# A change to a kernel

A Trainium2 kernel in raw Bass. Each change is traced through the code before it is run; then its result is given, and at the end why.

## The inputs

The reference program's inputs, by name, type and shape:

~~~text
x: float32 [128, 64, 128]
ctx_1024: float32 [128, 64, 128]
mask_BxS2_bf0: bool [128, 64]
L0_xattn_Wq: float32 [128, 1024]
L0_xattn_Wk: float32 [128, 1024]
L0_xattn_Wv: float32 [128, 1024]
L0_xattn_Wo: float32 [1024, 128]
L0_xattn_bo: float32 [128]
L0_ffn_ln_g: float32 [128]
L0_ffn_ln_b: float32 [128]
L0_ffn_rW: float32 [128, 8]
L0_ffn_rb: float32 [8]
L0_ffn_W1: float32 [8, 128, 256]
L0_ffn_b1: float32 [8, 256]
L0_ffn_W2: float32 [8, 256, 128]
L0_ffn_b2: float32 [8, 128]
~~~

## The kernel

This version passes the check below. Parts that the changes do not touch are left out, as marked.

~~~python
from contextlib import ExitStack
import concourse.bass as bass
from concourse import mybir
F32 = mybir.dt.float32
F32R = mybir.dt.float32r
BF16 = mybir.dt.bfloat16
U8 = mybir.dt.uint8
I32 = mybir.dt.int32
ALU = mybir.AluOpType
ACT = mybir.ActivationFunctionType
AX_X = mybir.AxisListType.X
P = 128
LN_EPS = 1e-5
NEG = -3.3895313892515355e38
TILE = 256
PAD_TOKEN = 20000.0
RING = 5
# ... lines 18 to 25 left out
ORDER_START = ["P2"] + [f"K{i}{a}" for i in (2, 3) for a in range(4)]
# ... lines 27 to 30 left out
def unit_owner(name):
    if name[0] == "K":
        return (0, 1) if name[2] == "0" else (1, 0)
    if name[0] == "V":
        return (2, 0)
    if name[0] == "P":
        return (2, 1)
    return {"T": (1, 0), "RZ": (1, 0), "RL": (0, 1), "RX": (0, 1)}[name if name[0] == "R" else "T"]
def total(order, who=None):
    return len(order) if who is None else sum(unit_owner(name)[who] for name in order)
class Group:
    def __init__(self, order, previous, base):
        self.order, self.previous, self.base = order, previous, base
# ... lines 44 to 47 left out
    def done(self, name, who=None):
        return self.count(who, self.order.index(name) + 1)
# ... lines 50 to 53 left out
        before = self.order[n] if n >= 0 else self.previous[n]
# ... lines 55 to 58 left out
    def bank(self, name):
        return (self.phase + self.order.index(name)) % RING
def xattn_ffn_kernel(nc, x, ctx_in, mask, Wq, Wk, Wv, Wo, bo, ln_g, ln_b, rW, rb, W1, b1, W2, b2, out):
    B, S, D = x.shape
    INNER = Wq.shape[1]
    DH = 64
    H = INNER // DH
    E, _, HF = W1.shape
    FC = HF // P
    NP = B * S // P
    GP = 4
    NG = NP // GP
    TG = GP * P
    NTOK = B * S
# ... lines 73 to 83 stand in the diff
            return es.enter_context(nc.sbuf_tensor(name, shape, dt))
        def sem(name):
            return es.enter_context(nc.semaphore(name))
        xs = sb("xs", [P, NP, D])
        c_in = sb("c_in", [P, GP, D])
        z = sb("z", [P, GP, D])
        SUB = 2 * P
        zT = [sb(f"zT{i}", [P, SUB]) for i in range(2)]
# ... lines 92 to 95 left out
        Nh = sb("Nh", [P, 2, H // 2, D], F32R)
        Nl = sb("Nl", [P, 2, H // 2, D], F32R)
        kf = sb("kf", [P, H, TG])
        kfs = [kf[:, 8 * i:8 * i + 8, :].rearrange("p h t -> p (h t)").rearrange("p (h t) -> p h t", t=2 * P)
               for i in range(2)]
        vf = [sb(f"vf{i}", [P, 2, H // 2, D]) for i in range(2)]
        pr = [sb(f"pr{i}", [P, H, S]) for i in range(2)]
        pT = sb("pT", [P, H // 2, P])
        mask_b = sb("mask_b", [P, NP, S], BF16)
        B1, B2 = FC * D, FC * D + FC
        experts = sb("experts", [P, E, 2 * HF + B2 + D])
        upper_b = sb("upper_b", [P, P], BF16)
        ones_b = sb("ones_b", [P, P], BF16)
        b2_parts = sb("b2_parts", [3, E, D], BF16)
# ... lines 110 to 118 stand in the diff
        vec_rows = sb("vec_rows", [E * FC + 2, P])
        vec_cols = sb("vec_cols", [P, E * FC + 2])
        b1c = vec_cols[:, 0:E * FC]
        gc = vec_cols[:, E * FC:E * FC + 1]
        bc = vec_cols[:, E * FC + 1:E * FC + 2]
        bc_wide = sb("bc_wide", [P, P])
        b1_sum = sb("b1_sum", [P, E * FC])
        rW_g = sb("rW_g", [P, E])
        rb_sum = sb("rb_sum", [P, E])
        rank = sb("rank", [P, E])
        region = sb("region", [P, E])
        half = sb("half", [P, 2 * GP])
# ... lines 131 to 144 left out
        wgt = sb("wgt", [P, 2, NP])
# ... lines 146 to 149 left out
        wq_s = kf[:, 0:2, :]
        wk_s = kf[:, 2:4, :]
# ... lines 152 to 160 stand in the diff
        cursor = [0]
        def part(*shape):
# ... lines 163 to 165 left out
            cols = flat[:, cursor[0]:cursor[0] + n]
# ... lines 167 to 194 left out
        tile_e_i = sb("tile_e_i", [P, NT], I32)
        next_i = sb("next_i", [P, E], I32)
# ... lines 197 to 202 stand in the diff
        ring = bank[0:RING]
        s_ps = bank[5:7]
        o_ps = bank[7]
# ... lines 206 to 215 stand in the diff
        sc_ps = sem("sc_ps")
        sm_st = sem("sm_st")
# ... lines 218 to 237 left out
        fold_ps, fold_ok = sem("fold_ps"), sem("fold_ok")
# ... lines 239 to 245 left out
        b2_ok = sem("b2_ok")
# ... lines 247 to 251 left out
        stored = sem("stored")
        block = es.enter_context(nc.Block())
# ... lines 254 to 259 stand in the diff
        start = Group(ORDER_START, None, lambda who: 0)
        tail = Group(ORDER_TAIL, ORDER_LAST,
                     lambda who: after_first(who) + total(ORDER, who) * (NG - 2) + total(ORDER_LAST, who))
        def group_of(g, first=False, last=False):
            if first:
                return Group(ORDER_FIRST, ORDER_START, lambda who: total(ORDER_START, who))
            return Group(ORDER_LAST if last else ORDER, ORDER,
                         lambda who: after_first(who) + total(ORDER, who) * (g - 1))
        @block.sync
# ... lines 269 to 279 stand in the diff
            sp.wait_ge(consts, CONSTS)
            sp.dma_start(slots[E * REGION:E * REGION + TILE, :].rearrange("(j p) c -> p j c", p=P),
                         pad_rows[:, :, :]).then_inc(pad_ok, 16)
            sp.wait_ge(st_ok, 9)
            sp.dma_start(xs[:, GP:2 * GP, :], x_t[:, GP:2 * GP, :]).then_inc(ld_x, 16)
            def load_next(gr, g, last=False):
                sp.wait_ge(unit, gr.done("P0"))
                sp.dma_start(c_in[:, :, :], c_t[:, bass.ds(g * GP + GP, GP), :]).then_inc(ld_c, 16)
                if not last:
                    sp.wait_ge(st_ok, 9 * g + 18)
                    sp.dma_start(xs[:, bass.ds(g * GP + 2 * GP, GP), :],
                                 x_t[:, bass.ds(g * GP + 2 * GP, GP), :]).then_inc(ld_x, 16)
# ... lines 292 to 324 left out
            with aligned_loop(mybir.EngineType.SP, 0, NG // 4 - 1) as gg:
                for buf in range(4):
                    g = 4 * gg + buf
                    sp.wait_ge(fin, FIN * g + FIN)
                    sp.dma_start(out_t[:, bass.ds(g * GP, GP), :], xs[:, bass.ds(g * GP, GP), :]).then_inc(stored, 16)
                    load_y(g + 4, buf)
            for g in range(NG - 4, NG):
                sp.wait_ge(fin, FIN * g + FIN)
                sp.dma_start(out_t[:, g * GP:g * GP + GP, :], xs[:, g * GP:g * GP + GP, :]).then_inc(stored, 16)
            sp.wait_ge(stored, 16 * NG)
# ... lines 335 to 343 stand in the diff
            pool.memset(group_step[:, :], float(2 * TG)).then_inc(consts, 1)
            pool.memset(pad_rows[:, :, :], 0.0).then_inc(consts, 1)
            for e in range(E):
                pool.memset(rank[:, e:e + 1], float(E - e)).then_inc(consts, 1)
                pool.memset(region[:, e:e + 1], float(REGION * e)).then_inc(consts, 1)
            pool.iota(zrow[:, :, D], pattern=[[1, GP]], base=0, channel_multiplier=2 * GP,
                      allow_small_or_imprecise_dtypes=True).then_inc(consts, 1)
            pool.iota(pad_ix[:, :, :], pattern=[[TILE, DEEP], [P, TILE // P]], base=2 * NTOK, channel_multiplier=1,
# ... lines 352 to 372 stand in the diff
                pool.tensor_tensor(idle_p[:, q:q + 1], half[:, 0:1], half[:, 0:1], ALU.mult).then_inc(idle_ok, 1)
            def deviations(m, n, dev):
                wide = m["rs"].shape[1]
                pool.tensor_tensor(m["rs"][:, :], m["ve"][:, :], half[:, 0:wide], ALU.pow).then_inc(dev, 1)
            def centre(m, src, dst, mid):
                pool.tensor_tensor(dst, src, m["mv"][:, :, 0].unsqueeze(2).to_broadcast([P, GP, D]),
                                   ALU.subtract).then_inc(mid, 1)
            def scaled(rs, src, dst, done):
                pool.tensor_tensor(dst, src, rs.unsqueeze(2).to_broadcast([P, GP, D]), ALU.mult).then_inc(done, GP)
            def prep(g, transposed=None, between=None, ahead=None):
                if transposed is not None:
                    pool.wait_ge(unit, transposed)
                rows = xs[:, bass.ds(g * GP, GP), :]
# ... lines 386 to 411 left out
            def x1_base(r):
# ... lines 413 to 416 left out
                pool.tensor_tensor(xs[:, bass.ds(r * GP, GP), :], xs[:, bass.ds(r * GP, GP), :], xp[:, :, :],
                                   ALU.add).then_inc(base_ok, 1)
            def send_rows(rows, ix, first, end):
                for q in range(first, end):
                    k, t = q // GP, q % GP
                    pool.indirect_dma_start(
                        out=slots, out_offset=bass.IndirectOffsetOnAxis(ap=ix[:, k, t:t + 1], axis=0),
                        in_=rows[:, t, :], in_offset=None).then_inc(sent, 16)
            def send_at(r, gr, name, q):
                pool.wait_ge(unit, gr.done(name))
                before_scatter(r, q)
                send_rows(zrow, slot_ix, q, q + 1)
            def send(r, rows=zrow, ix=slot_ix, upto=2 * GP):
                pool.wait_ge(zn_ok, GP * r + GP)
                if not (isinstance(r, int) and r == 0):
                    pool.wait_ge(tok_ok, r)
# ... lines 433 to 441 stand in the diff
            x1_base(0)
            send(0, upto=1)
            send_at(0, group_of(1), "V33", 1)
            send_at(0, group_of(2), "P0", 2)
            prep(3, group_of(2).done("P0"), between=lambda: send_at(0, group_of(2), "V00", 3),
# ... lines 447 to 484 left out
            pool.wait_ge(att_ps, 2 * NP)
# ... lines 486 to 488 left out
            for s in range(NT):
# ... lines 490 to 492 left out
                for j in range(TJ):
                    pool.indirect_dma_start(
                        out=mixed, out_offset=bass.IndirectOffsetOnAxis(ap=ix_i[buf][:, j:j + 1], axis=0),
# ... lines 496 to 509 stand in the diff
                act.activation(zT[par][:, :], ps[:, 0:SUB], ACT.Copy).then_inc(act_ev, 1)
                act.activation(cTh[par][:, :], ps[:, SUB:2 * SUB], ACT.Copy).then_inc(act_ev, 1)
            def key_unit(gr, name):
                act.wait_ge(unit, gr.done(name))
                u = 4 * (int(name[1]) % 2) + int(name[2])
# ... lines 515 to 534 stand in the diff
            def r_exp(r):
                act.wait_ge(lg_ok, r + 1)
                act.activation(rt[:, 1], rt[:, 0], ACT.Exp).then_inc(ex_ok, 1)
            def t_unit(gr, name, n, t):
# ... lines 539 to 546 stand in the diff
                if k == 0 and not (isinstance(n, int) and n < 2):
                    act.wait_ge(att_ps, 2 * n - 2)
                par_h, q4 = k // 2, k % 2
                for b in range(2):
                    act.activation(vf[par][64 * par_h:64 * par_h + 64, b, 4 * q4:4 * q4 + 4, :],
                                   ring[gr.bank(name)][64 * b:64 * b + 64, :].rearrange("p (j n) -> p j n", n=D),
                                   ACT.Copy).then_inc(act_ev, 1)
# ... lines 554 to 556 left out
                               ACT.Exp).then_inc(exped, 1)
            def group(g, first=False, last=False):
# ... lines 559 to 569 stand in the diff
                        t_unit(gr, f"T{i}0", n - 1, 0)
                    value_unit(gr, f"V{i}0", n, par)
# ... lines 572 to 581 left out
                    if keyed:
                        key_unit(gr, f"K{i}1")
                    value_unit(gr, f"V{i}2", n, par)
                    if keyed:
                        key_unit(gr, f"K{i}2")
                    if keyed and i % 2 == 1:
                        key_unit(gr, f"K{i}3")
                    value_unit(gr, f"V{i}3", n, par)
# ... lines 590 to 598 stand in the diff
                group(g)
            group(NG - 1, last=True)
            for t in range(2):
                t_unit(tail, f"T0{t}", NP - 1, t)
            r_unit(tail)
            r_exp(NG - 1)
            def hi_part(s, deep):
# ... lines 606 to 608 left out
                act.activation(z_hi[deep], bank[deep % 2][:, 0:TILE], ACT.Copy).then_inc(ch_hi, 1)
# ... lines 610 to 637 left out
            def scale_second(g, buf):
                act.wait_ge(yl[buf], 4 * (g - buf) + 16)
                for t in range(GP):
                    act.activation(y_in[buf][:, 1, t, :], y_in[buf][:, 1, t, :], ACT.Copy,
                                   scale=wgt[:, 1, bass.ds(g * GP + t, 1)]).then_inc(ysc, 1)
# ... lines 643 to 647 left out
        def _(pe):
            def split_product(ps, lh, ll, rh, rl):
# ... lines 650 to 684 stand in the diff
                    pe.wait_ge(dve_ev if before[0] else act_ev, before[1])
            def input_unit(gr, name, g, half):
                ring_free(gr, name)
                ps = ring[gr.bank(name)]
                pe.wait_ge(z_ok, GP * g + GP)
                for t in range(2):
                    pe.transpose(ps[:, t * P:(t + 1) * P], z[:, 2 * half + t, :], ident[:, :])
                pe.wait_ge(ld_c, 16 * g + 16)
# ... lines 693 to 734 left out
            def attend(n, par):
                if not (isinstance(n, int) and n == 0):
                    pe.wait_ge(att_ok, n)
                for t in range(2):
                    for j in range(4 * t, 4 * t + 4):
                        for b in range(2):
                            last = pe.matmul(o_ps[64 * b:64 * b + 64, 0:D], pT[:, j, 64 * b:64 * b + 64],
                                             vf[par][:, b, j, :], start=(j == 0), stop=(j == H // 2 - 1),
                                             skip_group_check=True)
                    last.then_inc(att_ps, 1)
            def scores(n, i):
                par, at = i // 2, P * (i % 2)
                heads = [s_ps[hf][:, :].rearrange("p (h s) -> p h s", s=S) for hf in range(2)]
                mrow = mask_b[:, n, :].unsqueeze(1).to_broadcast([P, 8, S])
# ... lines 749 to 762 stand in the diff
                toks = slice(P * (i % 2), P * (i % 2) + P)
                heads = (slice(None), k // 2, slice(4 * (k % 2), 4 * (k % 2) + 4), slice(None))
                split_product(ring[gr.bank(name)][:, :].rearrange("p (j n) -> p j n", n=D),
                              cTh[par][:, toks], cTl[par][:, toks], Nh[heads], Nl[heads]).then_inc(unit, 1)
            def key_unit(gr, name):
                ring_free(gr, name)
                u, par = 4 * (int(name[1]) % 2) + int(name[2]), 1 - int(name[1]) // 2
                for a in range(2):
                    last = split_product(ring[gr.bank(name)][:, SUB * a:SUB * (a + 1)], Ah[:, 2 * u + a, :],
                                         Al[:, 2 * u + a, :], cTh[par][:, :], cTl[par][:, :])
                last.then_inc(unit, 1)
            def group(g, first=False, last=False):
                gr, r = group_of(g, first, last), g - 1
                kept = start if first else group_of(0, True) if isinstance(g, int) and g == 1 else group_of(g - 1)
                for i in range(GP):
                    n, par = GP * g + i, i % 2
                    if f"P{i}" in gr.order:
                        input_unit(gr, f"P{i}", g + i // 2, 1 - i // 2)
                    if first and i == 0:
# ... lines 782 to 787 stand in the diff
                    keyed = not (last and i >= 2)
# ... lines 789 to 791 left out
                    if keyed:
                        if i % 2 == 0:
                            pe.wait_ge(dve_ev, gr.done(f"P{i}", 1))
                        key_unit(gr, f"K{i}0")
# ... lines 796 to 805 left out
                    if keyed:
                        key_unit(gr, f"K{i}2")
                    if not (first and i == 0):
                        pe.wait_ge(act_ev, gr.done(f"T{i}1", 0))
# ... lines 810 to 812 left out
                    if keyed and i % 2 == 1:
                        key_unit(gr, f"K{i}3")
# ... lines 815 to 827 stand in the diff
                group(g)
            group(NG - 1, last=True)
            for t in range(2):
                t_half(tail, f"T0{t}", NP - 1, 1, t)
            pe.wait_ge(act_ev, tail.done("T01", 0))
            attend(NP - 1, 1)
# ... lines 834 to 840 left out
            last.then_inc(fold_ps, 1)
# ... lines 842 to 886 left out
        def _(dve):
            def norm_stats(src, m, done, g):
                for t in range(GP):
                    dve.bn_stats(m["st"][:, t, :], src(t)).then_inc(done, 1)
                dve.wait_ge(done, 9 * g + 4)
                dve.memset(idle[:, :], 0.0)
                for t in range(GP):
                    dve.bn_aggr(m["mv"][:, t, :], m["st"][:, t, :]).then_inc(done, 1)
                dve.wait_ge(done, 9 * g + 8)
                dve.tensor_scalar(m["ve"][:, 0:GP], m["mv"][:, :, 1], LN_EPS, None, ALU.add).then_inc(done, 1)
            def twice_normed(r):
                dve.tensor_scalar(norm[1]["ve"][:, GP:2 * GP], norm[1]["mv"][:, :, 1], 1.0 + LN_EPS, LN_EPS * LN_EPS,
                                  ALU.mult, ALU.add).then_inc(s2_ok, 1)
# ... lines 900 to 962 stand in the diff
                                  ALU.subtract).then_inc(dve_ev, 1)
            def key_unit(gr, name):
                dve.wait_ge(unit, gr.done(name))
                u, par = 4 * (int(name[1]) % 2) + int(name[2]), 1 - int(name[1]) // 2
                dve.tensor_copy(kfs[par][:, 2 * u:2 * u + 2, :],
                                ring[gr.bank(name)].rearrange("p (h t) -> p h t", h=2)).then_inc(dve_ev, 1)
            def add_attention(n):
                dve.wait_ge(att_ps, 2 * n + 2)
                dve.tensor_tensor(xs[:, n, :], o_ps[:, 0:D], xs[:, n, :], ALU.add).then_inc(att_ok, 1)
            def shift_half(n, par, t):
                hs = slice(8 * t, 8 * t + 8)
                src = s_ps[t][:, :].rearrange("p (h s) -> p h s", s=S)
                dve.wait_ge(sc_ps, 2 * n + t + 1)
                dve.reduce_max(mx[:, par, hs], src, AX_X).then_inc(sm_st, 1)
# ... lines 977 to 1060 left out
            def group(g, first=False, last=False):
                gr, r = group_of(g, first, last), g - 1
                second = isinstance(g, int) and g == 1
                kept = group_of(0, True) if second else group_of(g - 1)
                for i in range(GP):
                    n, par = GP * g + i, i % 2
                    if not (first and i < 2):
                        if i == 2:
                            dve.wait_ge(bo_ok, g + 1)
# ... lines 1070 to 1075 stand in the diff
                        twice_normed(r)
                    if i == 2 and not first and not second:
# ... lines 1078 to 1080 left out
                    if i == 3 and not first:
                        route_a(gr, r, first=second)
                    if not (first and i < 2):
                        dve.wait_ge(unit, (gr if i else kept).done(f"T{i - 1 if i else 3}1"))
                    shift_half(n, par, 0)
                    shift_half(n, par, 1)
                    if f"K{i}0" in gr.order:
                        key_unit(gr, f"K{i}0")
                    if i == 3 and not first:
# ... lines 1090 to 1108 stand in the diff
                group(g)
            group(NG - 1, last=True)
            add_attention(NP - 2)
            add_attention(NP - 1)
            dve.wait_ge(att_ok, NP)
            norm_stats(lambda t: xs[:, (NG - 1) * GP + t, :], norm[1], s1_ok, NG - 1)
            twice_normed(NG - 1)
            dve.wait_ge(r1_ok, NG)
            for t in range(GP):
                dve.tensor_scalar(zlast[:, t, 0:D], xs[:, (NG - 1) * GP + t, :], norm[1]["mv"][:, t, 0:1],
                                  norm[1]["rs"][:, GP + t:GP + t + 1], ALU.subtract, ALU.mult).then_inc(zn_ok, 1)
# ... lines 1120 to 1147 left out
            step(dve.scalar_tensor_tensor(out=tile_row, in0=tile_e, scalar=float(REGION), in1=tile_st,
                                          op0=ALU.mult, op1=ALU.add))
            step(dve.tensor_copy(tile_row_i[:, :], tile_row))
            step(dve.tensor_scalar(tile_code, tile_e, -1.0, float(E), ALU.mult, ALU.add))
# ... lines 1152 to 1154 left out
            route_b(NG - 1)
            dve.wait_ge(fold_ps, 2)
# ... lines 1157 to 1163 stand in the diff
                src = experts[:, bass.ds(e, 1), :].rearrange("p a c -> p (a c)")
                if not isinstance(s, int) or s >= DEEP:
                    dve.wait_ge(dn_ps, s - DEEP + 1)
                dve.tensor_copy(w_r[deep], src[:, 0:2 * HF]).then_inc(wc_ok, 1)
                dve.tensor_copy(w_f[deep], src[:, 2 * HF:2 * HF + B2]).then_inc(wc_ok, 1)
                dve.tensor_copy(w_b[deep][:, :], b2_parts[:, bass.ds(e, 1), :].rearrange("p a d -> p (a d)")).then_inc(
                    wc_ok, 1)
            def lo_part(s, deep):
# ... lines 1172 to 1174 left out
                dve.tensor_tensor(z_lo[deep], bank[deep % 2][:, 0:TILE], z_hi[deep].bitcast(F32),
                                  ALU.subtract).then_inc(cl_lo, 1)
# ... lines 1177 to 1183 left out
            def places(s, deep):
# ... lines 1185 to 1202 left out
            def add_experts(g, buf):
# ... lines 1204 to 1211 left out
                base = xs[:, bass.ds(g * GP, GP), :]
# ... lines 1213 to 1238 left out
~~~

## The check

Each version is built for the chip and then run in the instruction-level simulator with its race detector on. The run must end, and the outputs must be finite and agree with the reference within bounds. A version can fail by a data race, a semaphore race, a deadlock, NaN or inf, wrong values, a read of memory that it has not written, or a refusal by the build. The simulator fills memory that was never written with NaN and refuses most reads of bytes that still belong to an earlier tile.

## Change 1, to the kernel above

~~~diff
--- before.py
+++ after.py
@@ -73,11 +73,12 @@
     REGION = NTOK + TILE
     NB_MAX = NTOK // TILE
     NT = 2 * NTOK // TILE + E
+    HS = S // 2
     assert S == 64 and D == P and H == 16 and E == 8 and FC == 2 and NG == 16 and NT % 8 == 0
     x_t = x.rearrange("(n two) s d -> (two s) n d", two=2)
     c_t = ctx_in.rearrange("(n two) s d -> (two s) n d", two=2)
     out_t = out.rearrange("(n two) s d -> (two s) n d", two=2)
-    CONSTS = 9 + 2 * E + 3 + 7
+    CONSTS = 8 + 2 * E + 3 + 4
     TAB_NEXT, TAB_ALL = 1, 19
     with ExitStack() as es:
         def sb(name, shape, dt=F32):
@@ -110,9 +111,9 @@
         not_first = sb("not_first", [3, 2])
         ident = sb("ident", [P, P])
         ident_b = sb("ident_b", [P, P], BF16)
+        turned_b = sb("turned_b", [P, P], BF16)
         causal = sb("causal", [P, P])
         causal_q = sb("causal_q", [P, S])
-        sel2 = sb("sel2", [2, P], BF16)
         bo_b = sb("bo_b", [P, D])
         rb_b = sb("rb_b", [P, E])
         rW_s = sb("rW_s", [P, E])
@@ -152,9 +153,8 @@
         wv_s = kf[:, 4:6, :]
         wo_s = kf[:, 6:8, :].rearrange("p a (j n) -> p (a j) n", n=D)
         wT = kf[:, 8:14, :].rearrange("p (w a) (j n) -> p w (a j) n", w=3, n=P)
-        mask_raw = es.enter_context(nc.sbuf_tensor("mask_raw", [2, NP, S], U8))
-        mask_row = vf[0][0:2, :, :, :].rearrange("p a j n -> p (a j n)").bitcast(BF16).rearrange(
-            "p (n s) -> p n s", s=S)
+        mask_all = sb("mask_all", [P, NP, S], U8)
+        warm_b = sb("warm_b", [P, 512], BF16)
         w1_raw = vf[1][:, :, :, :].rearrange("p a j n -> p (a j n)").rearrange("p (e f) -> p e f", f=HF)
         zlast = pr[0][:, :, :].rearrange("p h s -> p (h s)")[:, 0:GP * (D + 2)].rearrange("p (t c) -> p t c", t=GP)
         flat = kf[:, :, :].rearrange("p h t -> p (h t)")
@@ -197,6 +197,7 @@
         ix_i = [sb(f"ix_i{i}", [P, TJ], I32) for i in range(DEEP)]
         pad_ix = sb("pad_ix", [P, DEEP, TJ])
         k_tile = sb("k_tile", [P, NB_MAX])
+        mask_rows = nc.dram_tensor("mask_rows", [2, NP, S], U8, kind="Internal").ap()
         slots = nc.dram_tensor("slots", [REGION * E + TILE, D + 2], F32, kind="Internal").ap()
         mixed = nc.dram_tensor("mixed", [2 * B * S + DEEP * TILE, D], F32, kind="Internal").ap()
         bank = [es.enter_context(nc.psum_tensor(f"bank{i}", [P, 512], F32)) for i in range(8)]
@@ -206,10 +207,11 @@
         ld_w = [sem(f"ld_w{i}") for i in range(4)]
         ld_c = sem("ld_c")
         ld_m, ld_v, ld_e, ld_x, ld_b = (sem(n) for n in ("ld_m", "ld_v", "ld_e", "ld_x", "ld_b"))
-        consts, pro_t, pro_tc, pro_m, pro_h, pro_l = (
-            sem(n) for n in ("consts", "pro_t", "pro_tc", "pro_m", "pro_h", "pro_l"))
-        mrow_ok, mk_ps, mk_ok, cq_ok, vec_ps, vec_ok, w1_ok = (
-            sem(n) for n in ("mrow_ok", "mk_ps", "mk_ok", "cq_ok", "vec_ps", "vec_ok", "w1_ok"))
+        consts, id_ok, pro_t, pro_ta, pro_td, pro_m, pro_h, pro_l = (
+            sem(n) for n in ("consts", "id_ok", "pro_t", "pro_ta", "pro_td", "pro_m", "pro_h", "pro_l"))
+        e1_ok = sem("e1_ok")
+        warm_ok, mk_ok, cq_ok, vec_ps, vec_ok, w1_ok = (
+            sem(n) for n in ("warm_ok", "mk_ok", "cq_ok", "vec_ps", "vec_ok", "w1_ok"))
         unit = sem("unit")
         act_ev = sem("act_ev")
         dve_ev = sem("dve_ev")
@@ -254,6 +256,10 @@
         def aligned_loop(engine, first, end):
             return nc.Fori(first, end, engines=[engine], head_slot={engine: 0})
         ROUTE = 23
+        T_BANK = (0, 1, 2, 3, 5, 6)
+        F_BANK = (4, 5, 6, 7, 7, 5, 6, 7)
+        def quarter(k):
+            return slice(4 * (k // 2 % 2), 4 * (k // 2 % 2) + 4)
         FIN = GP + 1
         def after_first(who):
             return total(ORDER_START, who) + total(ORDER_FIRST, who)
@@ -269,11 +275,11 @@
         def _(sp):
             sp.dma_start(wq_s, Wq.rearrange("d (a n) -> d a n", a=2)).then_inc(ld_w[0], 16)
             sp.dma_start(wk_s, Wk.rearrange("d (a n) -> d a n", a=2)).then_inc(ld_w[1], 16)
+            sp.dma_start(xs[:, 0:GP, :], x_t[:, 0:GP, :]).then_inc(ld_x, 16)
+            sp.dma_start(c_in[:, :, :], c_t[:, 0:GP, :]).then_inc(ld_c, 16)
             sp.dma_start(wv_s, Wv.rearrange("d (a n) -> d a n", a=2)).then_inc(ld_w[2], 16)
             sp.dma_start(wo_s, Wo.rearrange("(j p) n -> p j n", p=P)).then_inc(ld_w[3], 16)
-            sp.dma_start(xs[:, 0:GP, :], x_t[:, 0:GP, :]).then_inc(ld_x, 16)
-            sp.dma_start(c_in[:, :, :], c_t[:, 0:GP, :]).then_inc(ld_c, 16)
-            sp.dma_start(w1_raw, W1.rearrange("e d f -> d e f")).then_inc(ld_e, 16)
+            sp.dma_start(experts[:, :, 0:HF], W1.rearrange("e d f -> d e f")).then_inc(ld_e, 16)
             for e in range(E):
                 sp.dma_start(experts[:, e, 2 * HF:2 * HF + FC * D].rearrange("p (c n) -> p c n", n=D),
                              W2[e].rearrange("(c p) n -> p c n", p=P)).then_inc(ld_e, 16)
@@ -335,9 +341,11 @@
         @block.gpsimd
         def _(pool):
             pool.memset(ident[:, :], 0.0).then_inc(consts, 1)
+            pool.wait_ge(consts, 1)
+            pool.affine_select(out=ident[:, :], in_=ident[:, :], compare_op=ALU.not_equal, fill=1.0,
+                               base=0, pattern=[[-1, P]], channel_multiplier=1).then_inc(id_ok, 1)
             pool.memset(ident_b[:, :], 0.0).then_inc(consts, 1)
             pool.memset(causal[:, :], 0.0).then_inc(consts, 1)
-            pool.memset(sel2[:, :], 1.0).then_inc(consts, 1)
             pool.memset(half[:, :], -0.5).then_inc(consts, 1)
             pool.memset(upper_b[:, :], 1.0).then_inc(consts, 1)
             pool.memset(ones_b[:, :], 1.0).then_inc(consts, 1)
@@ -352,21 +360,14 @@
                       allow_small_or_imprecise_dtypes=True).then_inc(consts, 1)
             pool.iota(k_tile[:, :], pattern=[[TILE, NB_MAX]], base=0, channel_multiplier=0,
                       allow_small_or_imprecise_dtypes=True).then_inc(consts, 1)
-            pool.wait_ge(consts, CONSTS - 7)
+            pool.wait_ge(consts, CONSTS - 4)
             pool.memset(pad_rows[:, :, D:D + 1], PAD_TOKEN).then_inc(consts, 1)
             pool.affine_select(out=upper_b[:, :], in_=upper_b[:, :], compare_op=ALU.is_gt, fill=0.0,
                                base=0, pattern=[[1, P]], channel_multiplier=-1).then_inc(consts, 1)
-            pool.affine_select(out=ident[:, :], in_=ident[:, :], compare_op=ALU.not_equal, fill=1.0,
-                               base=0, pattern=[[-1, P]], channel_multiplier=1).then_inc(consts, 1)
             pool.affine_select(out=ident_b[:, :], in_=ident_b[:, :], compare_op=ALU.not_equal, fill=1.0,
                                base=0, pattern=[[-1, P]], channel_multiplier=1).then_inc(consts, 1)
             pool.affine_select(out=causal[:, :], in_=causal[:, :], compare_op=ALU.is_ge, fill=NEG,
                                base=0, pattern=[[-1, P]], channel_multiplier=1).then_inc(consts, 1)
-            pool.affine_select(out=sel2[:, :], in_=sel2[:, :], compare_op=ALU.is_ge, fill=0.0,
-                               base=0, pattern=[[1, P]], channel_multiplier=-S).then_inc(consts, 1)
-            pool.wait_ge(consts, CONSTS - 1)
-            pool.affine_select(out=sel2[:, :], in_=sel2[:, :], compare_op=ALU.is_ge, fill=0.0,
-                               base=S - 1, pattern=[[-1, P]], channel_multiplier=S).then_inc(consts, 1)
             def before_scatter(r, q=0):
                 if not (isinstance(r, int) and r == 0):
                     pool.wait_ge(idle_ok, 2 * GP * (r - 1) + q + 1)
@@ -433,9 +434,19 @@
                 pool.wait_ge(ix_ok, r + 1)
                 before_scatter(r)
                 send_rows(rows, ix, 0, upto)
+            def split_w1():
+                pool.wait_ge(ld_e, 16 * (E + 1))
+                pool.wait_ge(vec_ok, 1)
+                high, low = experts[:, :, 0:HF], experts[:, :, HF:2 * HF]
+                pool.tensor_scalar(low, high, gc, None, ALU.mult).then_inc(e1_ok, 1)
+                pool.wait_ge(e1_ok, 1)
+                pool.tensor_copy(high.bitcast(F32R), low).then_inc(e1_ok, 1)
+                pool.wait_ge(e1_ok, 2)
+                pool.tensor_tensor(low.bitcast(F32R), low, high, ALU.subtract).then_inc(e1_ok, 1)
             pool.wait_ge(ld_v, 16 * 7)
             prep(0)
             prep(1, group_of(0, True).done("P0"))
+            split_w1()
             prep(2, group_of(1).done("P0"))
             x1_centre(0, first=True)
             z2_rows(0, first=True)
@@ -496,14 +507,18 @@
                         in_=y_sb[buf][:, j, :], in_offset=None).then_inc(out_s[buf], 16)
         @block.scalar
         def _(act):
-            act.dma_start(mask_raw[:, :, :], mask.rearrange("(n two) s -> two n s", two=2)).then_inc(ld_m, 16)
+            act.dma_start(mask_rows, mask.rearrange("(n two) s -> two n s", two=2)).then_inc(ld_m, 16)
             act.dma_start(vec_rows[0:E * FC, :], b1.rearrange("e (c p) -> (e c) p", p=P)).then_inc(ld_v, 16)
             act.dma_start(vec_rows[E * FC:E * FC + 1, :], ln_g.rearrange("(a d) -> a d", a=1)).then_inc(ld_v, 16)
             act.dma_start(vec_rows[E * FC + 1:E * FC + 2, :], ln_b.rearrange("(a d) -> a d", a=1)).then_inc(ld_v, 16)
             act.dma_start(bo_b[:, :], bo.rearrange("(a d) -> a d", a=1).to_broadcast([P, D])).then_inc(ld_v, 16)
             act.dma_start(rb_b[:, :], rb.rearrange("(a d) -> a d", a=1).to_broadcast([P, E])).then_inc(ld_v, 16)
             act.dma_start(rW_s[:, :], rW).then_inc(ld_v, 16)
-            act.dma_start(experts[:, :, 2 * HF + B2:], b2.rearrange("(a e) d -> a e d", a=1).to_broadcast([P, E, D])).then_inc(ld_v, 16)
+            act.dma_start(experts[0:3, :, 2 * HF + B2:], b2.rearrange("(a e) d -> a e d", a=1).to_broadcast([3, E, D])).then_inc(ld_v, 16)
+            act.wait_ge(ld_m, 16)
+            for two in range(2):
+                act.dma_start(mask_all[64 * two:64 * two + 64, :, :],
+                              mask_rows[two:two + 1, :, :].to_broadcast([S, NP, S])).then_inc(ld_m, 16)
             def input_unit(gr, name, par):
                 act.wait_ge(unit, gr.done(name))
                 ps = ring[gr.bank(name)]
@@ -515,20 +530,23 @@
                 par = 1 - int(name[1]) // 2
                 act.activation(kfs[par][:, 2 * u:2 * u + 2, :],
                                ring[gr.bank(name)].rearrange("p (h t) -> p h t", h=2), ACT.Copy).then_inc(act_ev, 1)
-            for k in range(3):
+            def turned(k):
                 act.wait_ge(pro_t, k + 1)
                 act.activation(wT[:, k // 2, 4 * (k % 2):4 * (k % 2) + 4, :],
-                               bank[k].rearrange("p (j n) -> p j n", n=P), ACT.Copy).then_inc(pro_tc, 1)
+                               bank[T_BANK[k]].rearrange("p (j n) -> p j n", n=P), ACT.Copy).then_inc(pro_ta, 1)
             Ap = Ah[:, :, :].rearrange("p (q two) d -> p two q d", two=2)
-            for k in range(8):
+            def folded(k):
                 act.wait_ge(pro_m, k + 1)
-                src = bank[k].rearrange("p (j n) -> p j n", n=D)
+                src = bank[F_BANK[k]].rearrange("p (j n) -> p j n", n=D)
                 if k < 4:
-                    act.activation(Ap[:, k // 2, 4 * (k % 2):4 * (k % 2) + 4, :], src, ACT.Copy,
-                                   scale=DH ** -0.5).then_inc(pro_h, 1)
+                    act.activation(Ap[:, k % 2, quarter(k), :], src, ACT.Copy, scale=DH ** -0.5).then_inc(pro_h, 1)
                 else:
-                    act.activation(Nh[:, (k - 4) // 2, 4 * (k % 2):4 * (k % 2) + 4, :], src,
-                                   ACT.Copy).then_inc(pro_h, 1)
+                    act.activation(Nh[:, k % 2, quarter(k), :], src, ACT.Copy).then_inc(pro_h, 1)
+            for k in range(3):
+                turned(k)
+            for k in range(4):
+                folded(k)
+            turned(4)
             def r_unit(gr):
                 act.wait_ge(unit, gr.done("RZ"))
                 act.activation(z2T[:, :], ring[gr.bank("RZ")][:, :], ACT.Copy).then_inc(act_ev, 1)
@@ -539,8 +557,9 @@
                 act.wait_ge(unit, gr.done(name))
                 if not (isinstance(n, int) and n == 0):
                     act.wait_ge(att_ps, 2 * n + t - 1)
-                act.activation(pT[:, 4 * t:4 * t + 4, :], ring[gr.bank(name)].rearrange("p (j n) -> p j n", n=P),
-                               ACT.Copy).then_inc(act_ev, 1)
+                src = ring[gr.bank(name)].rearrange("p (jb x q) -> p jb x q", x=2, q=HS)
+                dst = pT[:, 4 * t:4 * t + 4, :].rearrange("p j (b x q) -> p (j b) x q", b=2, x=2)
+                act.activation(dst, src[:, :, ::-1, :] if t else src, ACT.Copy).then_inc(act_ev, 1)
             def value_unit(gr, name, n, par):
                 act.wait_ge(unit, gr.done(name))
                 k = int(name[2])
@@ -559,11 +578,6 @@
                 gr, r = group_of(g, first, last), g - 1
                 for i in range(GP):
                     n, par = GP * g + i, i % 2
-                    if first and i < 2:
-                        if i == 0:
-                            act.wait_ge(mk_ps, 8)
-                        else:
-                            act.wait_ge(w1_ok, 5)
                     if i % 2 == 0 and not (last and i == 2):
                         input_unit(gr, f"P{i}", 1 - i // 2)
                     if not (first and i == 0):
@@ -590,9 +604,15 @@
                     if keyed and i % 2 == 0:
                         key_unit(gr, f"K{i}3")
             input_unit(start, "P2", 0)
-            for name in ORDER_START[1:]:
-                if unit_owner(name)[0]:
-                    key_unit(start, name)
+            key_unit(start, "K21")
+            folded(4)
+            folded(5)
+            key_unit(start, "K22")
+            key_unit(start, "K23")
+            folded(6)
+            folded(7)
+            for k in range(1, 4):
+                key_unit(start, f"K3{k}")
             group(0, first=True)
             group(1)
             with aligned_loop(mybir.EngineType.Activation, 2, NG - 1) as g:
@@ -650,35 +670,39 @@
                 pe.matmul(ps, lh, rh, start=True, stop=False)
                 pe.matmul(ps, lh, rl, start=False, stop=False)
                 return pe.matmul(ps, ll, rh, start=False, stop=True)
-            pe.wait_ge(consts, CONSTS)
-            for k in range(6):
+            def turn(k):
                 w = (wq_s, wk_s, wv_s)[k // 2]
                 pe.wait_ge(ld_w[k // 2], 16)
                 for j in range(4):
-                    last = pe.transpose(bank[k][:, j * P:(j + 1) * P], w[:, k % 2, j * P:(j + 1) * P], ident[:, :])
+                    last = pe.transpose(bank[T_BANK[k]][:, j * P:(j + 1) * P], w[:, k % 2, j * P:(j + 1) * P],
+                                        ident[:, :])
                 last.then_inc(pro_t, 1)
-            pe.wait_ge(pro_tc, 6)
-            pe.wait_ge(ld_w[3], 16)
-            for k in range(8):
-                hp, q4 = (k // 2) % 2, k % 2
-                rows = slice(64 * hp, 64 * hp + 64)
-                if k == 4:
-                    pe.wait_ge(ld_v, 16 * 7)
-                    pe.transpose(bank[7][:, 0:E * FC + 2], vec_rows[:, :],
-                                 ident[0:E * FC + 2, 0:E * FC + 2]).then_inc(vec_ps, 1)
-                if k == 7:
-                    pe.wait_ge(vec_ok, 1)
+            def fold(k):
                 for q in range(4):
-                    j = 4 * q4 + q
-                    lhs = wT[rows, 1, j, :] if k < 4 else wT[rows, 2, j, :]
-                    rhs = wT[rows, 0, j, :] if k < 4 else wo_s[rows, j, :]
-                    last = pe.matmul(bank[k][:, q * D:(q + 1) * D], lhs, rhs, start=True, stop=True)
-                last.then_inc(pro_m, 1)
-            pe.wait_ge(mrow_ok, 2)
-            for k in range(8):
-                pe.wait_ge(pro_l, k + 1)
-                pe.matmul(bank[k][:, :].rearrange("p (n s) -> p n s", s=S), sel2[:, :],
-                          mask_row[:, 8 * k:8 * k + 8, :], start=True, stop=True).then_inc(mk_ps, 1)
+                    for half in range(2):
+                        j = quarter(k).start + q
+                        rows = slice(64 * half, 64 * half + 64)
+                        lhs = wT[rows, 1 if k < 4 else 2, j, :]
+                        rhs = wT[rows, 0, j, :] if k < 4 else wo_s[rows, j, :]
+                        last = pe.matmul(bank[F_BANK[k + half]][:, q * D:(q + 1) * D], lhs, rhs, start=True, stop=True)
+                        if q == 3:
+                            last.then_inc(pro_m, 1)
+            def warm(times):
+                for _ in range(times):
+                    pe.matmul(bank[7][:, :], warm_b[:, 0:P], warm_b[:, :], start=True, stop=True)
+            pe.wait_ge(warm_ok, 1)
+            warm(9)
+            pe.wait_ge(id_ok, 1)
+            for k in range(4):
+                turn(k)
+            warm(2)
+            pe.wait_ge(pro_ta, 3)
+            pe.wait_ge(pro_td, 1)
+            for k in (0, 2):
+                fold(k)
+            for k in range(4, 6):
+                pe.wait_ge(pro_l, k - 2)
+                turn(k)
             def ring_free(gr, name):
                 before = gr.freed(name)
                 if before is not None:
@@ -749,14 +773,22 @@
                 for hf in range(2):
                     if not (isinstance(n, int) and n == 0):
                         pe.wait_ge(shifted, 2 * n + hf - 1)
-                    pe.matmul(heads[hf], ident_b[:, :], mrow, start=True, stop=False, skip_group_check=True)
+                    pe.matmul(heads[hf], (ident_b, turned_b)[hf][:, :], mrow, start=True, stop=False,
+                              skip_group_check=True)
+                def block_product(hf, b, late_q, late_k):
+                    place, q, k = 64 * b + HS * (late_q ^ hf), at + 64 * b + HS * late_q, at + 64 * b + HS * late_k
+                    return pe.matmul(heads[hf][place:place + HS, :, HS * late_k:HS * late_k + HS],
+                                     zT[par][:, q:q + HS], kfs[par][:, 8 * hf:8 * hf + 8, k:k + HS],
+                                     start=False, stop=True, skip_group_check=True)
                 for hf in range(2):
                     for b in range(2):
-                        cols = slice(at + 64 * b, at + 64 * b + 64)
-                        last = pe.matmul(heads[hf][64 * b:64 * b + 64], zT[par][:, cols],
-                                         kfs[par][:, 8 * hf:8 * hf + 8, cols],
-                                         start=False, stop=True, skip_group_check=True)
-                    last.then_inc(sc_ps, 1)
+                        for late_q in range(2):
+                            block_product(hf, b, late_q, 0)
+                for b in range(2):
+                    for hf in range(2):
+                        last = block_product(hf, b, 1, 1)
+                        if b == 1:
+                            last.then_inc(sc_ps, 1)
             def value_unit(gr, name, i):
                 ring_free(gr, name)
                 k, par = int(name[2]), i // 2
@@ -782,6 +814,8 @@
                         pe.wait_ge(fold_ok, 1)
                     if i % 2 == 0:
                         keys = kept if i == 0 else gr
+                        if i == 0:
+                            pe.wait_ge(mk_ok, g + 1)
                         pe.wait_ge(act_ev, keys.done("K33" if i == 0 else "K13", 0))
                         pe.wait_ge(dve_ev, keys.done("K30" if i == 0 else "K10", 1))
                     scores(n, i)
@@ -815,13 +849,29 @@
                     value_unit(gr, f"V{i}3", i)
                     if keyed and i % 2 == 0:
                         key_unit(gr, f"K{i}3")
-            pe.wait_ge(mk_ok, 8)
             input_unit(start, "P2", 0, 0)
+            pe.wait_ge(ld_v, 16 * 7)
+            pe.wait_ge(pro_l, 4)
+            pe.transpose(bank[7][:, 0:E * FC + 2], vec_rows[:, :],
+                         ident[0:E * FC + 2, 0:E * FC + 2]).then_inc(vec_ps, 1)
+            pe.wait_ge(act_ev, start.done("P2", 0))
+            pe.wait_ge(dve_ev, start.done("P2", 1))
+            pe.wait_ge(ld_w[3], 16)
+            pe.wait_ge(pro_ta, 4)
+            pe.wait_ge(pro_td, 2)
+            for k in range(2):
+                key_unit(start, f"K2{k}")
+            pe.wait_ge(vec_ok, 1)
+            fold(4)
+            for k in range(2, 4):
+                key_unit(start, f"K2{k}")
+            pe.wait_ge(pro_l, 5)
+            fold(6)
+            for k in range(4):
+                key_unit(start, f"K3{k}")
             pe.wait_ge(vec_ok, 2)
-            pe.matmul(bank[6][:, 0:E], bc_wide[:, :], rW_s[:, :], start=True, stop=True).then_inc(fold_ps, 1)
-            pe.wait_ge(dve_ev, start.done("P2", 1))
-            for name in ORDER_START[1:]:
-                key_unit(start, name)
+            pe.wait_ge(pro_l, 8)
+            pe.matmul(bank[7][:, 0:E], bc_wide[:, :], rW_s[:, :], start=True, stop=True).then_inc(fold_ps, 1)
             group(0, first=True)
             group(1)
             with aligned_loop(mybir.EngineType.PE, 2, NG - 1) as g:
@@ -900,63 +950,45 @@
             def prep_stats(g):
                 dve.wait_ge(ld_x, 16 * g + 16)
                 norm_stats(lambda t: xs[:, g * GP + t, :], norm[0], st_ok, g)
-            for k in range(3, 6):
+            def turned(k):
                 dve.wait_ge(pro_t, k + 1)
                 dve.tensor_copy(wT[:, k // 2, 4 * (k % 2):4 * (k % 2) + 4, :],
-                                bank[k].rearrange("p (j n) -> p j n", n=P)).then_inc(pro_tc, 1)
-            def split_w1(k):
+                                bank[T_BANK[k]].rearrange("p (j n) -> p j n", n=P)).then_inc(pro_td, 1)
+            def split_b2(k):
+                b2 = experts[0:3, :, 2 * HF + B2:]
                 if k == 0:
-                    dve.wait_ge(ld_e, 16 * (E + 1))
-                    dve.tensor_scalar(w1_raw, w1_raw, gc, None, ALU.mult).then_inc(w1_ok, 1)
-                elif k == 1:
-                    dve.wait_ge(w1_ok, 3)
-                    dve.tensor_copy(experts[:, :, 0:HF].bitcast(F32R), w1_raw).then_inc(w1_ok, 1)
+                    dve.tensor_scalar(not_first[:, :], upper_b[0:3, 1:3], 1.0, None, ALU.subtract).then_inc(b2_ok, 1)
+                elif k % 2 == 1:
+                    dve.wait_ge(b2_ok, k)
+                    dve.tensor_copy(b2_parts[:, :, :], b2).then_inc(b2_ok, 1)
                 else:
-                    dve.wait_ge(w1_ok, 4)
-                    dve.tensor_tensor(experts[:, :, HF:2 * HF].bitcast(F32R), w1_raw, experts[:, :, 0:HF],
-                                      ALU.subtract).then_inc(w1_ok, 1)
-            def split_b2():
-                dve.tensor_scalar(not_first[:, :], upper_b[0:3, 1:3], 1.0, None, ALU.subtract).then_inc(b2_ok, 1)
-                b2 = experts[0:3, :, 2 * HF + B2:]
-                for k in range(2):
-                    dve.tensor_copy(b2_parts[:, :, :], b2).then_inc(b2_ok, 1)
-                    dve.wait_ge(b2_ok, 2 * k + 2)
-                    dve.scalar_tensor_tensor(out=b2, in0=b2_parts[:, :, :], scalar=not_first[:, k:k + 1], in1=b2,
-                                             op0=ALU.mult, op1=ALU.add).then_inc(b2_ok, 1)
-                    dve.wait_ge(b2_ok, 2 * k + 3)
-                dve.tensor_copy(b2_parts[:, :, :], b2).then_inc(b2_ok, 1)
-            prep_stats(0)
-            dve.wait_ge(ld_m, 16)
-            for k in range(2):
-                dve.tensor_scalar(mask_row[:, 32 * k:32 * k + 32, :], mask_raw[:, 32 * k:32 * k + 32, :], NEG, None,
-                                  ALU.mult).then_inc(mrow_ok, 1)
-            dve.wait_ge(consts, CONSTS)
-            for b in range(2):
-                dve.tensor_copy(causal_q[64 * b:64 * b + 64, :],
-                                causal[64 * b:64 * b + 64, 64 * b:64 * b + 64]).then_inc(cq_ok, 1)
+                    dve.wait_ge(b2_ok, k)
+                    dve.scalar_tensor_tensor(out=b2, in0=b2_parts[:, :, :], scalar=not_first[:, k // 2 - 1:k // 2],
+                                             in1=b2, op0=ALU.mult, op1=ALU.add).then_inc(b2_ok, 1)
             Ahp = Ah[:, :, :].rearrange("p (q two) d -> p two q d", two=2)
             Alp = Al[:, :, :].rearrange("p (q two) d -> p two q d", two=2)
-            for k in range(8):
+            def folded(k):
                 dve.wait_ge(pro_h, k + 1)
-                src = bank[k].rearrange("p (j n) -> p j n", n=D)
-                js = slice(4 * (k % 2), 4 * (k % 2) + 4)
+                src = bank[F_BANK[k]].rearrange("p (j n) -> p j n", n=D)
+                js = quarter(k)
                 if k < 4:
-                    dve.scalar_tensor_tensor(out=Alp[:, k // 2, js, :], in0=src, scalar=DH ** -0.5,
-                                             in1=Ahp[:, k // 2, js, :].bitcast(F32), op0=ALU.mult,
+                    dve.scalar_tensor_tensor(out=Alp[:, k % 2, js, :], in0=src, scalar=DH ** -0.5,
+                                             in1=Ahp[:, k % 2, js, :].bitcast(F32), op0=ALU.mult,
                                              op1=ALU.subtract).then_inc(pro_l, 1)
                 else:
-                    dve.tensor_tensor(Nl[:, (k - 4) // 2, js, :], src, Nh[:, (k - 4) // 2, js, :].bitcast(F32),
+                    dve.tensor_tensor(Nl[:, k % 2, js, :], src, Nh[:, k % 2, js, :].bitcast(F32),
                                       ALU.subtract).then_inc(pro_l, 1)
-                if k == 3:
-                    dve.wait_ge(vec_ps, 1)
-                    dve.tensor_copy(vec_cols[:, :], bank[7][:, 0:E * FC + 2]).then_inc(vec_ok, 1)
-                    dve.wait_ge(vec_ok, 1)
-                    dve.tensor_copy(bc_wide[:, :], bc.to_broadcast([P, P])).then_inc(vec_ok, 1)
-            dve.wait_ge(cq_ok, 2)
-            for k in range(8):
-                dve.wait_ge(mk_ps, k + 1)
-                dve.tensor_tensor(mask_b[:, 8 * k:8 * k + 8, :], bank[k].rearrange("p (n s) -> p n s", s=S),
-                                  causal_q[:, :].unsqueeze(1).to_broadcast([P, 8, S]), ALU.min).then_inc(mk_ok, 1)
+            dve.memset(warm_b[:, :], 0.5).then_inc(warm_ok, 1)
+            turned(3)
+            prep_stats(0)
+            for k in range(4):
+                folded(k)
+            turned(5)
+            def masks(g):
+                pairs = bass.ds(g * GP, GP)
+                dve.scalar_tensor_tensor(out=mask_b[:, pairs, :], in0=mask_all[:, pairs, :], scalar=NEG,
+                                         in1=causal_q[:, :].unsqueeze(1).to_broadcast([P, GP, S]), op0=ALU.mult,
+                                         op1=ALU.min).then_inc(mk_ok, 1)
             def input_unit(gr, name, par):
                 dve.wait_ge(act_ev, gr.done(name, 0))
                 dve.tensor_tensor(cTl[par][:, :], ring[gr.bank(name)][:, SUB:2 * SUB], cTh[par][:, :].bitcast(F32),
@@ -1070,6 +1102,8 @@
                         add_attention(n - 2)
                     if i == 0 and not last:
                         prep_stats(g + 1)
+                        if not first:
+                            masks(g + 1)
                     if i == 1 and not first:
                         dve.wait_ge(att_ok, GP * g)
                         norm_stats(lambda t: xs[:, r * GP + t, :], norm[1], s1_ok, r)
@@ -1090,19 +1124,34 @@
                         route_c(gr, r)
                     normalize_half(n, par, 0)
                     normalize_half(n, par, 1)
-                    if first and i == 0:
-                        for k in range(3):
-                            split_w1(k)
-                        dve.wait_ge(ld_v, 16 * 7)
-                        split_b2()
+                    if first:
+                        if i == 0:
+                            dve.wait_ge(ld_v, 16 * 7)
+                            split_b2(0)
+                        split_b2(i + 1)
+                    if second and i == 0:
+                        split_b2(5)
             input_unit(start, "P2", 0)
+            dve.wait_ge(vec_ps, 1)
+            dve.tensor_copy(vec_cols[:, :], bank[7][:, 0:E * FC + 2]).then_inc(vec_ok, 1)
+            dve.wait_ge(vec_ok, 1)
+            dve.tensor_copy(bc_wide[:, :], bc.to_broadcast([P, P])).then_inc(vec_ok, 1)
+            key_unit(start, "K20")
+            for k in range(4, 8):
+                folded(k)
+            dve.wait_ge(consts, CONSTS)
+            for b in range(2):
+                dve.tensor_copy(causal_q[64 * b:64 * b + 64, :],
+                                causal[64 * b:64 * b + 64, 64 * b:64 * b + 64]).then_inc(cq_ok, 1)
+            dve.wait_ge(cq_ok, 2)
+            dve.wait_ge(ld_m, 48)
+            masks(0)
+            masks(1)
+            key_unit(start, "K30")
             dve.wait_ge(fold_ps, 1)
-            dve.tensor_tensor(rb_sum[:, :], bank[6][:, 0:E], rb_b[:, :], ALU.add).then_inc(fold_ok, 1)
+            dve.tensor_tensor(rb_sum[:, :], bank[7][:, 0:E], rb_b[:, :], ALU.add).then_inc(fold_ok, 1)
             dve.tensor_scalar(rW_g[:, :], rW_s[:, :], gc, None, ALU.mult).then_inc(w1_ok, 1)
             dve.tensor_copy(next_slot[:, :], region[:, :]).then_inc(w1_ok, 1)
-            for name in ORDER_START[1:]:
-                if unit_owner(name)[1]:
-                    key_unit(start, name)
             group(0, first=True)
             group(1)
             with aligned_loop(mybir.EngineType.DVE, 2, NG - 1) as g:
@@ -1157,7 +1206,8 @@
             dve.tensor_tensor(experts[:, :, 2 * HF + B1:2 * HF + B2],
                               bank[6][:, 0:E * FC].rearrange("p (e c) -> p e c", c=FC),
                               b1c.rearrange("p (e c) -> p e c", c=FC), ALU.add).then_inc(w1_ok, 1)
-            dve.wait_ge(w1_ok, 6)
+            dve.wait_ge(w1_ok, 3)
+            dve.wait_ge(e1_ok, 3)
             dve.wait_ge(b2_ok, 6)
             def weights(s, deep):
                 e = dve.value_load(tile_e_i[0:1, bass.ds(s, 1)], min_val=0, max_val=E - 1)
~~~

### Trace

1. Hunks in the diff's order.
- Constants: adds `HS = 32`; `CONSTS` goes from 9+2E+10 to 8+2E+7.
- Buffers: adds `turned_b` [P, P] BF16, `mask_all`, `warm_b` and DRAM `mask_rows`; drops `sel2`, `mask_raw`, `mask_row`.
- Semaphores: adds `id_ok`, `pro_ta`, `pro_td`, `e1_ok`, `warm_ok`; drops `pro_tc`, `mrow_ok`, `mk_ps`.
- Adds `T_BANK`, `F_BANK`, `quarter`.
- SP: reorders the loads; W1 goes straight into `experts`.
- Pool: `ident` is built first; new `split_w1`.
- ACT: mask bounced through DRAM, b2 on 3 partitions, `turned`/`folded`, reversed halves in `t_unit`, folds mixed with start keys.
- PE: `turn`, `fold`, `warm`; scores in 32-row blocks with `turned_b`; wait on `mk_ok`; new start order.
- DVE: `masks(g)`, spread `split_b2`, new start order, final waits `w1_ok` 3 and `e1_ok` 3.

2. `CONSTS`. The memsets are ident, ident_b, causal, half, upper_b, ones_b, group_step and pad_rows, which is 8. Then come 2E, three iotas, and pad column, upper_b, ident_b and causal, which is 4. The total matches, and `CONSTS - 4` is everything before those four. `pool.wait_ge(consts, 1)` has only the ident memset in front of it, so no other increment can meet it. The ident select counts on `id_ok`, which PE waits for before its first transpose.

3. Prologue banks. Turns 0 to 3 fill banks 0 to 3. `fold(0)` writes banks 4 and 5, `fold(2)` banks 6 and 7, after `pro_ta` 3 and `pro_td` 1, so wT parts 0 and 1 are complete. `turn(4)` reuses bank 5 after `pro_l` 2 (folds 0 and 1 evacuated); `turn(5)` reuses bank 6 after `pro_l` 3. The vec transpose takes bank 7 after `pro_l` 4. `fold(4)` writes banks 7 and 5, after `vec_ok` 1 and `pro_ta` 4. `fold(6)` writes banks 6 and 7, after `pro_td` 2 and `pro_l` 5. The rW product takes bank 7 after `pro_l` 8. The two row halves of a fold go to two different banks, so the collision that the Trainium skill's PSUM page describes between row tiles in one bank is avoided. `warm_b` is written before `warm_ok`.

4. Does a start key unit overwrite weights still needed? `kfs[0]` spans kf 0 to 7. K20 to K23 write kf 0 to 3, where wq and wk have been turned already. K30 to K33 write kf 4 to 7, which hold wv and wo. PE issues `fold(6)` before K30. The TensorE page says matmuls start and complete in program order, so the `unit` count for K30 implies the folds have read wo. This closes.

5. Could the mixed orders lock? PE runs P2, vec, K20, K21, fold 4, K22, K23, fold 6, K30 to K33. ACT takes P2, K21, folds 4 and 5, K22, K23, folds 6 and 7, K31 on. DVE takes P2, vec, K20, folds 4 to 7, masks, K30. Each consumer follows PE's order; PE's wait for `pro_l` 5 needs only ACT fold 4 and DVE fold 4. The masks wait on DMA and constants, not on PE. No cycle shows.

6. Masks. `mask_rows` is written at `ld_m` 16, which ACT waits for; the two broadcasts bring it to 48, which DVE waits for. `mk_ok` is 2 after `masks(0)` and `masks(1)`. Group g adds `masks(g+1)` for g = 1 to 14, and PE wants g+1: group 0 needs 1, group 8 needs 9, group 15 needs 16. The counts fit. DVE waited for `consts` at CONSTS before `masks(0)`, so the first `mk_ok` also covers `ident_b` for PE.

7. `split_w1`: Pool waits for `ld_e` 16(E+1) and `vec_ok` 1, then scales, rounds and subtracts with `e1_ok` 1 and 2 between. The final DVE part waits for `e1_ok` 3. `w1_ok` now counts rW_g, next_slot and the final add, which is 3. `split_b2` runs k = 0 to 5 with waits 1 to 5 and ends at 6, as `weights` needs. The left-out fold lines near 834 may hold further waits; nothing is concluded from them.

8. Score blocks. For hf 0, `place` is 64b + 32·late_q; for hf 1 the two halves swap. Output starts are 0, 32, 64 and 96, which the TensorE page allows as column tiles. The early-query, late-key block is skipped, and causal masking leaves it at `NEG`. For hf 1 the mask must be moved by the same swap, which is the purpose of the new stationary operand. `t_unit` undoes it with `src[:, :, ::-1, :]` for t = 1; p, (j b), x and q fit both sides.

9. Who writes that stationary operand? The line is `pe.matmul(heads[hf], (ident_b, turned_b)[hf][:, :], mrow, start=True, ...)`. For hf 1 it reads all 128×128 of `turned_b`. The name occurs in the diff at `turned_b = sb("turned_b", [P, P], BF16)` and in this matmul only. The Pool hunk gives `ident_b` a memset and an affine_select and gives `turned_b` none; step 2's count leaves no room for one on `consts`. DVE's start hunk copies only causal halves. ACT's `turned(k)` writes `wT`, despite the similar name.

10. Could an unprinted line write it? Left-out lines are unchanged, and the passing kernel had no `turned_b`, so none can name it. It is a separate allocation, not a view of another buffer, so no write under another name fills it either. `mk_ok` orders this read after the masks, but no write to `turned_b` exists to be ordered. The fault stands: unit (g = 0, i = 0) reads memory never written. The fill is NaN, so every score in `s_ps[1]` would become NaN and spread through the softmax.

11. Weighing. Semaphores, banks and ring reuse close as far as printed, and the block partitions are legal. The unwritten `turned_b` is met in the first `scores` call, on every schedule. The defect is the read itself; NaN is its consequence, and would be the symptom if only values were inspected. The forecast is a failure by a read of never-written memory, with NaN as the next most likely report.

Verdict before the run: it reads memory that it has not written, or goes out of bounds (chance of passing: 3 in 100).

### Result

The version read memory that it had not written, or went out of bounds.

~~~text
RuntimeError: Attempt to read data for sbuf tensor turned_b (id: 33) accessed memory that's uninitialized
~~~

## Trying a fix

Steps 9 and 10 found this fault: the message's `turned_b` is the stationary operand that `scores` reads for hf 1 with no writer; id 33 is only its tensor number. A repair must supply `ident_b` with 32-column halves swapped per block, ordered before `mk_ok`.

~~~diff
--- before.py
+++ after.py
@@ -1144,5 +1144,9 @@
                 dve.tensor_copy(causal_q[64 * b:64 * b + 64, :],
                                 causal[64 * b:64 * b + 64, 64 * b:64 * b + 64]).then_inc(cq_ok, 1)
-            dve.wait_ge(cq_ok, 2)
+            turned_cols = turned_b[:, :].rearrange("p (b x q) -> p b x q", b=2, x=2)
+            ident_cols = ident_b[:, :].rearrange("p (b x q) -> p b x q", b=2, x=2)
+            for late in range(2):
+                dve.tensor_copy(turned_cols[:, :, late, :], ident_cols[:, :, 1 - late, :]).then_inc(cq_ok, 1)
+            dve.wait_ge(cq_ok, 4)
             dve.wait_ge(ld_m, 48)
             masks(0)
~~~

Two copies fill all 128 columns after `consts` reaches CONSTS, so `ident_b` is complete. Column m gets its one in row m XOR 32, matching `place`. Waiting for `cq_ok` 4 before `masks(0)` lets `mk_ok` order both copies before PE's read. No buffer is added. The risks are a left-out use of `cq_ok` or `w1_ok`, and a fault in the block scores that the early stop hid; both look less likely than a pass. Chance of passing: 86 in 100.

The patched version passed the check.

The pass confirms that `turned_b` now has a writer that finishes before `scores` reads it, and that the outputs computed through the block scores agree with the reference within bounds in the simulator; the patched version was not run on a chip. The patch cures the fault and keeps the whole change, at the price of two more DVE copies before `masks(0)`. The order need not go through `mk_ok`, as the try had it: Pool could write the matrix instead, after waiting for its `ident_b` select, if PE waits for that write before its read (not run).

## Why change 1 failed

The rule that decides the case is the stated check's: a version can fail by a read of memory that it has not written, and here the matmul for hf 1 reads all of `turned_b`. Before the change, both score banks took their mask through `ident_b`, which Pool fills with a memset and an `affine_select`.

A run on a chip would meet the fault too: the product would use whatever bytes lay in `turned_b`, so the mask in `s_ps[1]` could be wrong (from the code; not run).

The trace in hindsight. The forecast was right, and steps 9 and 10 decided it. The recount holds: CONSTS 8 + 2E + 7, `mk_ok` 2 after the start and g + 1 wanted, `w1_ok` 3, `e1_ok` 3, `b2_ok` 6. One phrase in step 9 is too narrow: the DVE start hunk copies not only causal halves but also `vec_cols`, `bc_wide` and `next_slot`. None of these writes `turned_b`, so the finding stands. The passing run supports the closures on banks, start order and mask counts, in the simulator alone. Step 7 left the omitted fold lines open; the pass shows no failure from them there. Step 8 gave the purpose of `turned_b` from its use, and the copies of the patched version, which exchange `late` and `1 - late`, agree with it.

To carry over. When a change adds a buffer and swaps it in as an operand, search for the instruction that writes it, under that name or through a view of it, and for the wait that orders that write before the first read. A similar helper name, such as `turned(k)`, which writes `wT`, is not a writer.
